# A change to a kernel

A Trainium2 kernel in Tile. Each change is traced through the code before it is run; then its result is given, and at the end why.

## The inputs

From the reference program:

~~~python
kernel_name = 'mk_prb_d1_jaxref_r4_a6d52a'
~~~

The reference program's inputs, by name, type and shape:

~~~text
L0_attn_x: float32 [1, 4096, 256]
L0_attn_Wq: float32 [256, 256]
L0_attn_bq: float32 [256]
L0_attn_Wk: float32 [256, 256]
L0_attn_bk: float32 [256]
L0_attn_Wv: float32 [256, 256]
L0_attn_bv: float32 [256]
L0_attn_Wo: float32 [256, 256]
L0_attn_bo: float32 [256]
L0_attn_gamma: float32 [256]
L0_attn_beta: float32 [256]
L0_attn_W1: float32 [256, 1024]
L0_attn_b1: float32 [1024]
L0_attn_W2: float32 [1024, 256]
L0_attn_b2: float32 [256]
L0_ffn_gate_w: float32 [8, 256]
L0_ffn_gate_b: float32 [8]
L0_ffn_up_w: float32 [8, 816, 256]
L0_ffn_up_b: float32 [8, 816]
L0_ffn_gp_w: float32 [8, 816, 256]
L0_ffn_gp_b: float32 [8, 816]
L0_ffn_down_w: float32 [8, 256, 816]
L0_ffn_down_b: float32 [8, 256]
~~~

## The kernel

This version passes the check below.

~~~python
from contextlib import ExitStack
import concourse.bass as bass
import concourse.tile as tile
from concourse import mybir
from concourse.masks import make_identity
from concourse._compat import with_exitstack
F32 = mybir.dt.float32
F16 = mybir.dt.float16
I32 = mybir.dt.int32
AF = mybir.ActivationFunctionType
ALU = mybir.AluOpType
AX = mybir.AxisListType
ET = mybir.EngineType
PSUM = bass.MemoryType.PSUM
P = 128
S = 4096
D = 256
DC = D // P
H = 8
DH = D // H
WIN = 64
F1 = 1024
FC1 = F1 // P
E = 8
FE = 816
FCE = -(-FE // P)
REM = FE % P
REM_UP = P // 2
FM = FE - REM
FCM = FM // P
NT = S // P
G = 512
NG = S // G
TG = G // P
B = 2 * P
TB = B // P
TILES = (2 * S - E) // P + E
PAIRS = 2 * S // B
SINGLES = TILES - PAIRS * TB
MOST = S // B
MAYBE_PAIRS = (PAIRS - 2, PAIRS - 1)
MAYBE_SINGLES = (0, 1, 2)
PAIR = [(u * TB, TB, u) for u in range(PAIRS)]
SINGLE = [(PAIRS * TB + k, 1, PAIRS + k) for k in range(SINGLES)]
UNITS = [u for u in PAIR if u[2] not in MAYBE_PAIRS]
for _n, _k in enumerate(k for k in range(SINGLES) if k not in MAYBE_SINGLES):
    UNITS.insert(4 * _n + 3, SINGLE[_k])
ALWAYS = len(UNITS)
MAYBE = [SINGLE[0], PAIR[PAIRS - 2], SINGLE[1], PAIR[PAIRS - 1], SINGLE[2]]
UNITS += MAYBE
BLOCKS = len(UNITS)
GW, UW, RW, BW = 0, DC * FM, 2 * DC * FM, 2 * DC * FM + DC * P
GU = BW + 2 * FCM + 1
DN = FCE * D + D
HQ = 4
AHEAD = 4
EPS = 1e-5
MASKED = -1e30
LOWEST = -3e38
@with_exitstack
def block_kernel(ctx: ExitStack, tc: tile.TileContext, a: dict, out: bass.AP):
    nc = tc.nc
    right = tc.default_side
    left = bass.opposite_side(right)
    def pool(stack, name, side=left, bufs=1, **kw):
        return stack.enter_context(
            tc.tile_pool(name=name, bufs=bufs, side=side, reuse_waits="tile", **kw)
        )
    const = pool(ctx, "const")
    small = pool(ctx, "small", bufs=3)
    wexp = pool(ctx, "wexp", bufs=2)
    dram = ctx.enter_context(tc.tile_pool(name="dram", bufs=1, space=bass.MemoryType.DRAM))
    psm = ctx.enter_context(tc.tile_pool(name="psm", bufs=7, space=PSUM))
    pso = ctx.enter_context(tc.tile_pool(name="pso", bufs=1, space=PSUM))
    xnd = dram.tile([S, D], F32, tag="xnd", name="xnd")
    x1d = dram.tile([S, D], F32, tag="x1d", name="x1d")
    done = dram.tile([TILES * P, D], F32, tag="done", name="done")
    def rows(table, at, n):
        return table[at * P : (at + n) * P, :].rearrange("(t p) d -> p t d", p=P)
    def bank(name):
        return psm.tile([P, G], F32, tag="bank", name=name)
    def halves(pb):
        return pb.rearrange("p (t n) -> p t n", t=2)
    ident = const.tile([P, P], F32, tag="ident", name="ident")
    make_identity(nc, ident)
    order = ctx.enter_context(ExitStack())
    order.enter_context(
        tc.manual_schedule(engines={ET.PE, ET.Activation, ET.DVE, ET.Pool, ET.SP})
    )
    def column(name, n, where=const):
        t = where.tile([P, n], F32, tag=name, name=name)
        nc.sync.dma_start(out=t, in_=a[name])
        return t
    def row(name, n=D, where=const):
        t = where.tile([P, n], F32, tag=name, name=name)
        nc.sync.dma_start(out=t, in_=a[name].partition_broadcast(P))
        return t
    def matrix(where, name, n, chunks):
        t = where.tile([P, chunks, n], F32, tag=name, name=name)
        nc.sync.dma_start(out=t, in_=a[name].rearrange("(c p) n -> p c n", p=P))
        return t
    slot = const.tile([P, 2, NT], I32, tag="slot", name="slot")
    share = const.tile([P, 2, NT], F32, tag="share", name="share")
    expert = const.tile([P, BLOCKS], I32, tag="expert", name="expert")
    token = const.tile([P, TILES], I32, tag="token", name="token")
    used = const.tile([P, len(MAYBE)], I32, tag="used", name="used")
    mv2 = const.tile([P, NT, 2], F32, tag="mv2", name="mv2")
    def bcast(ap, n, at):
        shape = list(ap.shape)
        shape.insert(at, n)
        return ap.unsqueeze(at).to_broadcast(shape)
    eps = const.tile([P, 1], F32, tag="eps", name="eps")
    nc.gpsimd.memset(eps, EPS)
    def root_of(mv, n, name):
        y = small.tile([P, n], F32, tag=f"y{n}", name=f"y_{name}")
        nc.scalar.activation(y, mv[:, :, 1], AF.Sqrt, bias=eps)
        return y
    def rstd_of(mv, y, n, name):
        nc.vector.reciprocal(y, y)
        yield
        t = small.tile([P, n], F32, tag=f"t{n}", name=f"t_{name}")
        nc.vector.tensor_tensor(t, y, y, ALU.mult)
        yield
        nc.vector.scalar_tensor_tensor(t, mv[:, :, 1], EPS, t, ALU.add, ALU.mult)
        yield
        nc.vector.tensor_scalar(t, t, -0.5, 1.5, ALU.mult, ALU.add)
        yield
        r = small.tile([P, n], F32, tag=f"r{n}", name=f"r_{name}")
        nc.vector.tensor_tensor(r, y, t, ALU.mult)
        yield r
    def moments(mv, x, name):
        st = small.tile([P, 6], F32, tag="st", name=f"st_{name}")
        nc.vector.bn_stats(st, x)
        nc.vector.bn_aggr(mv, st)
    def expert_of(b):
        column = UNITS[b][2]
        return expert[0:1, column : column + 1]
    def load_gu(b):
        e = nc.sync.value_load(expert_of(b), min_val=0, max_val=E - 1)
        w = wexp.tile([P, GU], F32, tag="wg", name=f"wg{b}")
        nc.sync.dma_start(
            out=w, in_=a["gate_up"][bass.ds(e, 1), :, :].rearrange("e p n -> p (e n)")
        )
        return w
    def load_down(b):
        e = nc.sync.value_load(expert_of(b), min_val=0, max_val=E - 1)
        w = wexp.tile([P, DN], F32, tag="wd", name=f"wd{b}")
        nc.sync.dma_start(out=w, in_=a["down"][bass.ds(e, 1), :, :].rearrange("e p n -> p (e n)"))
        return w
    att = ctx.enter_context(ExitStack())
    wqkv = pool(att, "wqkv", right)
    mask = wqkv.tile([P, 4, 2 * P], F32, tag="mask", name="mask")
    bqs = wqkv.tile([P, DC], F32, tag="bqs", name="bqs")
    xnT = wqkv.tile([P, DC, S + 2 * WIN], F32, tag="xnT", name="xnT")
    nc.gpsimd.memset(xnT[:, :, 0:WIN], 0.0)
    nc.gpsimd.memset(xnT[:, :, S + WIN :], 0.0)
    kv = pool(att, "kv", right)
    kts, qts, vts = {}, {}, {}
    def project(w, c, lo, n, name):
        pb = bank(f"{name}_{c}")
        for k in range(DC):
            nc.tensor.matmul(
                pb[:, 0:n],
                w[:, k, c * P : (c + 1) * P],
                xnT[:, k, lo : lo + n],
                start=(k == 0),
                stop=(k == DC - 1),
            )
        return pb
    def keys(g, c):
        list(keys_(g, c))
    def queries(g, c, early):
        list(queries_(g, c, early))
    def values(b, n, early):
        list(values_(b, n, early))
    def keys_(g, c):
        n = G if g < NG else P
        if g < NG and c == 0:
            kts[g] = kv.tile([P, DC, G + P], F32, tag="kt", name=f"kt{g}", bufs=AHEAD + 1)
        pb = project(Wk, c, g * G, n, f"k{g}")
        yield
        bias = bk[:, c : c + 1]
        if g < NG:
            nc.scalar.activation(kts[g][:, c, 0:G], pb, AF.Identity, bias=bias)
        if g > 0:
            nc.scalar.activation(kts[g - 1][:, c, G:], pb[:, 0:P], AF.Identity, bias=bias)
    def queries_(g, c, early):
        if c == 0:
            qts[g] = kv.tile([P, DC, G], F32, tag="qt", name=f"qt{g}", bufs=AHEAD)
        pb = project(Wq, c, WIN + g * G, G, f"q{g}")
        yield
        if early:
            nc.scalar.activation(
                qts[g][:, c, :],
                pb,
                AF.Identity,
                bias=bqs[:, c : c + 1],
                scale=float(DH) ** -0.5,
            )
        else:
            nc.vector.tensor_scalar(
                qts[g][:, c, :], pb, bq[:, c : c + 1], float(DH) ** -0.5, ALU.add, ALU.mult
            )
    def values_(b, n, early):
        vt = kv.tile([P, n, D], F32, tag=f"vt{n}", name=f"vt{b}", bufs=2 * AHEAD + 2 if n == 2 else 1)
        pb = halves(bank(f"v{b}"))
        for t in range(n):
            for k in range(DC):
                nc.tensor.matmul(
                    pb[:, t, :],
                    xnT[:, k, (b + t) * P : (b + t + 1) * P],
                    Wv[:, k, :],
                    start=(k == 0),
                    stop=(k == DC - 1),
                )
        for t in range(n):
            vts[b + t] = vt[:, t, :]
        yield
        if early:
            nc.scalar.copy(vt, pb[:, 0:n, :])
        else:
            nc.vector.tensor_copy(vt, pb[:, 0:n, :])
    def make_mask():
        nc.gpsimd.memset(mask, 0.0)
        for kind in range(4):
            def keep(base, step, channel, m=mask[:, kind, :]):
                nc.gpsimd.affine_select(
                    out=m,
                    in_=m,
                    compare_op=ALU.is_ge,
                    fill=MASKED,
                    base=base,
                    pattern=[[step, 2 * P]],
                    channel_multiplier=channel,
                )
            keep(0, 1, -1)
            keep(2 * WIN, -1, 1)
            if kind == 0:
                keep(-WIN, 1, 0)
            if kind == 3:
                keep(2 * P - WIN - 1, -1, 0)
    with ExitStack() as early:
        route = pool(early, "route")
        def cube(name, n=1):
            shape = [P, NT, E] if n == 1 else [P, n, NT, E]
            return route.tile(shape, F32, tag=name, name=name)
        def col(name, n=1):
            shape = [P, NT] if n == 1 else [P, n, NT]
            return route.tile(shape, F32, tag=name, name=name)
        warm = small.tile([P, 1], F32, tag="warm", name="warm")
        nc.scalar.activation(warm, eps, AF.Sqrt)
        def counted(name, pattern, base, channel, shape, dtype=F32):
            whole = route.tile([P] + shape, I32, tag=f"{name}_i", name=f"{name}_i")
            nc.gpsimd.iota(whole, pattern, base=base, channel_multiplier=channel)
            t = route.tile([P] + shape, dtype, tag=name, name=name)
            nc.gpsimd.tensor_copy(t, whole)
            return t
        idx = counted("idx", [[0, NT], [1, E]], -E, 0, [NT, E])
        PAD = NT // 2
        run = [
            route.tile([P, PAD + NT, E], F16, tag=f"run{k}", name=f"run{k}") for k in range(2)
        ]
        for k in range(2):
            nc.gpsimd.memset(run[k][:, 0:PAD, :], 0.0)
        below = route.tile([P, P], F16, tag="below", name="below")
        ones = route.tile([P, P], F16, tag="ones", name="ones")
        nc.gpsimd.memset(ones, 1.0)
        nc.gpsimd.memset(below, 1.0)
        nc.gpsimd.affine_select(
            out=below,
            in_=below,
            compare_op=ALU.is_gt,
            fill=0.0,
            base=0,
            pattern=[[1, P]],
            channel_multiplier=-1,
        )
        edge = counted("edge", [[P, 2], [B, MOST]], 0, 0, [2, MOST])
        ends = [
            route.tile([P, 2, E + E], F32, tag=f"ends{k}", name=f"ends{k}") for k in range(2)
        ]
        for k in range(2):
            nc.gpsimd.memset(ends[k][:, :, 0:E], 0.0)
        QT = NT // 2
        once = {n: counted(f"once{n}", [[1, n]], 0, 0, [n], F16) for n in (P, TILES)}
        number = counted("number", [[P, NT]], -S // 2, 1, [NT], F16)
        pair_i = route.tile([P, BLOCKS + 1], I32, tag="pair_i", name="pair_i")
        nc.gpsimd.iota(pair_i[:, 0:PAIRS], [[1, PAIRS]], base=0, channel_multiplier=0)
        nc.gpsimd.iota(
            pair_i[:, PAIRS:], [[1, (SINGLES + 1) // TB], [0, TB]], base=PAIRS, channel_multiplier=0
        )
        pair_no = route.tile([P, BLOCKS + 1], F32, tag="pair_no", name="pair_no")
        nc.gpsimd.tensor_copy(pair_no, pair_i)
        single_no = counted("single_no", [[-1, SINGLES]], SINGLES - 1, 0, [SINGLES])
        reach = route.tile([P, 2, len(MAYBE)], F32, tag="reach", name="reach")
        for n, (first, tiles, _) in enumerate(MAYBE):
            nc.gpsimd.memset(reach[:, 0, n : n + 1], float(first))
            nc.gpsimd.memset(reach[:, 1, n : n + 1], float(TILES - (first + tiles - 1)))
        lg = cube("lg")
        with ExitStack() as ln:
            xin = pool(ln, "xin", bufs=4)
            mvs, xs, xns, roots, scales = {}, {}, {}, {}, {}
            def load(g):
                xs[g] = xin.tile([P, TG, D], F32, tag="x", name=f"x{g}")
                nc.sync.dma_start(out=xs[g], in_=rows(a["x"], g * TG, TG))
            def scaling(g):
                r = None
                for r in rstd_of(mvs[g], roots[g], TG, f"a{g}"):
                    yield
                shift = small.tile([P, TG], F32, tag="shift", name=f"shift{g}")
                nc.vector.scalar_tensor_tensor(
                    shift, mvs[g][:, :, 0], -1.0, r, ALU.mult, ALU.mult
                )
                scales[g] = (r, shift)
            def stats(g):
                pieces = scaling(g - 1) if g > 0 else iter(())
                if g < NG:
                    mvs[g] = small.tile([P, TG, 2], F32, tag="mv", name=f"mv{g}")
                    sts = small.tile([P, TG, 6], F32, tag="sts", name=f"sts{g}")
                    for t in range(TG):
                        nc.vector.bn_stats(sts[:, t, :], xs[g][:, t, :])
                        if t > 0:
                            if t > 1:
                                next(pieces, None)
                            nc.vector.bn_aggr(mvs[g][:, t - 1, :], sts[:, t - 1, :])
                            next(pieces, None)
                    nc.vector.bn_aggr(mvs[g][:, TG - 1, :], sts[:, TG - 1, :])
                list(pieces)
            def root(g):
                roots[g] = root_of(mvs[g], TG, f"a{g}")
            def normal(g):
                r, shift = scales[g]
                xns[g] = xin.tile([P, TG, D], F32, tag="xn", name=f"xn{g}", bufs=3)
                mine = 0 if 0 < g < NG - 1 else 2
                for t in range(TG):
                    to, x, scale, add = (
                        xns[g][:, t, :],
                        xs[g][:, t, :],
                        r[:, t : t + 1],
                        shift[:, t : t + 1],
                    )
                    if t >= mine:
                        nc.gpsimd.tensor_scalar(to, x, scale, add, ALU.mult, ALU.add)
                    else:
                        nc.scalar.activation(to, x, AF.Identity, bias=add, scale=scale)
            def turn(g):
                for c in range(DC):
                    pt = bank(f"ptx{g}_{c}")
                    for t in range(TG):
                        nc.tensor.transpose(
                            pt[:, t * P : (t + 1) * P], xns[g][:, t, c * P : (c + 1) * P], ident
                        )
                    to = xnT[:, c, WIN + g * G : WIN + (g + 1) * G]
                    if c > 0 and g == NG - 1:
                        nc.vector.tensor_copy(to, pt)
                    else:
                        nc.scalar.copy(to, pt)
                nc.sync.dma_start(out=rows(xnd, g * TG, TG), in_=xns[g])
            pls = {}
            def logits(g):
                pls[g] = pl = bank(f"pl{g}")
                n = P // TG
                for c in range(DC):
                    for t in range(TG):
                        lo = WIN + g * G + t * P
                        nc.tensor.matmul(
                            pl[t * n : (t + 1) * n, 0:P],
                            gate_w[:, c, :],
                            xnT[:, c, lo : lo + P],
                            start=(c == 0),
                            stop=(c == DC - 1),
                        )
                lt = route.tile([P, P], F32, tag="lt", name=f"lt{g}", bufs=2)
                return lt
            def logits_by_token(g, lt):
                nc.tensor.transpose(pls[g][:, P : 2 * P], lt, ident)
            def add_bias(g):
                pl = pls.pop(g)
                nc.vector.tensor_tensor(
                    lg[:, g * TG : (g + 1) * TG, :],
                    pl[:, P : 2 * P].rearrange("p (t n) -> p t n", t=TG)[:, :, 0:E],
                    bcast(gate_b, TG, 1),
                    ALU.add,
                )
            def work():
                for g in range(AHEAD + 1):
                    for c in range(DC):
                        yield keys_(g, c)
                    if g == AHEAD:
                        break
                    for c in range(DC):
                        yield queries_(g, c, True)
                    if g == 0:
                        list(values_(0, 1, True))
                    for t in range(1, TG, 2):
                        yield values_(g * TG + t, 2, True)
            def deal(n):
                for _ in range(n):
                    list(next(todo))
            todo = work()
            lts = {}
            for g in range(4):
                load(g)
                if g == 0:
                    gate_w = matrix(const, "gate_w", P // TG, DC)
                    gate_b = row("gate_b", E)
                elif g == 1:
                    Wk, bk = matrix(wqkv, "Wk", D, DC), column("bk", DC)
                elif g == 2:
                    Wq, bq = matrix(wqkv, "Wq", D, DC), column("bq", DC)
            Wv, Wo = matrix(wqkv, "Wv", D, DC), matrix(wqkv, "Wo", D, DC)
            bv, bo = column("bv", DC, wqkv), row("bo", where=wqkv)
            copies = iter(())
            for g in range(NG + 3):
                if g <= NG:
                    stats(g)
                if g < NG:
                    root(g)
                if g > 2:
                    lt = lts.pop(g - 3)
                    if g - 3 < NG - 1:
                        nc.scalar.copy(lt, pls[g - 3][:, 0:P])
                    else:
                        nc.vector.tensor_copy(lt, pls[g - 3][:, 0:P])
                    list(copies)
                if 1 < g <= NG + 1:
                    turn(g - 2)
                if 0 < g <= NG:
                    normal(g - 1)
                    if g + 3 < NG:
                        load(g + 3)
                if g == 2:
                    nc.vector.tensor_scalar(bqs, bq, float(DH) ** -0.5, None, ALU.mult)
                if g > 2:
                    logits_by_token(g - 3, lt)
                if g > 3:
                    add_bias(g - 4)
                if 1 < g < NG:
                    copies = next(todo)
                    next(copies)
                if 1 < g <= NG + 1:
                    lts[g - 2] = logits(g - 2)
            deal(1)
            add_bias(NG - 1)
        onehot = pool(early, "onehot", bufs=2)
        def repeated(n):
            t = onehot.tile([P, n, QT], F16, tag=f"all{n}", name=f"all{n}", bufs=1)
            nc.gpsimd.tensor_copy(t, bcast(once[n], QT, 2))
            return t
        row_of, col_of = repeated(P), repeated(TILES)
        make_mask()
        def wide(t):
            return bcast(t, E, 2)
        hots = route.tile([P, 2, NT, E], F16, tag="hots", name="hots")
        def largest(k, values):
            most = col(f"most{k}")
            nc.vector.tensor_reduce(most, values, AX.X, ALU.max)
            equal = cube("equal")
            nc.vector.tensor_tensor(equal, values, wide(most), ALU.is_equal)
            nc.vector.tensor_tensor(equal, equal, idx, ALU.mult)
            first = col("first")
            nc.vector.tensor_reduce(first, equal, AX.X, ALU.min)
            nc.vector.tensor_tensor(hots[:, k], idx, wide(first), ALU.is_equal)
            return most
        m1 = largest(0, lg)
        rest = cube("rest")
        nc.vector.scalar_tensor_tensor(rest, hots[:, 0], LOWEST, lg, ALU.mult, ALU.add)
        largest(1, rest)
        both = run[0][:, PAD:, :]
        nc.vector.tensor_tensor(both, hots[:, 0], hots[:, 1], ALU.add)
        step, at = 1, 0
        while step < NT:
            nc.vector.tensor_tensor(
                run[1 - at][:, PAD:, :],
                run[at][:, PAD:, :],
                run[at][:, PAD - step : PAD + NT - step, :],
                ALU.add,
            )
            step, at = 2 * step, 1 - at
        upto = run[at]
        deal(4)
        count = bank("count")
        for k, m in enumerate((below, ones)):
            nc.tensor.matmul(
                count[:, k * E : (k + 1) * E], m, upto[:, PAD + NT - 1, :], start=True, stop=True
            )
        place = cube("place")
        nc.vector.tensor_tensor(place, hots[:, 0], hots[:, 1], ALU.add)
        nc.vector.tensor_tensor(place, upto[:, PAD:, :], place, ALU.subtract)
        sc = cube("sc")
        nc.vector.tensor_tensor(sc, lg, wide(m1), ALU.subtract)
        nc.scalar.activation(sc, sc, AF.Exp)
        counts = route.tile([P, 2, E], F32, tag="counts", name="counts")
        nc.vector.tensor_copy(counts, count[:, 0 : 2 * E].rearrange("p (k e) -> p k e", k=2))
        more = route.tile([P, 2, E, MOST], F32, tag="more", name="more")
        for k in range(2):
            nc.vector.tensor_tensor(
                more[:, k], bcast(counts[:, 1, :], MOST, 2), bcast(edge[:, k, :], E, 1), ALU.is_gt
            )
        nc.vector.tensor_reduce(ends[0][:, :, E:], more, AX.X, ALU.add)
        odd = route.tile([P, E], F32, tag="odd", name="odd")
        nc.vector.scalar_tensor_tensor(
            odd, ends[0][:, 1, E:], float(B), counts[:, 0, :], ALU.mult, ALU.subtract
        )
        step, at = 1, 0
        while step < E:
            nc.vector.tensor_tensor(
                ends[1 - at][:, :, E:],
                ends[at][:, :, E:],
                ends[at][:, :, E - step : 2 * E - step],
                ALU.add,
            )
            step, at = 2 * step, 1 - at
        pairs_before, pairs_to = (ends[at][:, 1, lo : lo + E] for lo in (E - 1, E))
        odds = route.tile([P, E + 1], F32, tag="odds", name="odds")
        nc.vector.tensor_tensor(
            odds, ends[at][:, 0, E - 1 :], ends[at][:, 1, E - 1 :], ALU.subtract
        )
        late = cube("late")
        nc.vector.tensor_tensor(late, place, bcast(odd, NT, 1), ALU.is_ge)
        base = route.tile([P, E], F32, tag="base", name="base")
        nc.vector.scalar_tensor_tensor(
            base, pairs_before, float(B), counts[:, 0, :], ALU.mult, ALU.add
        )
        jump = route.tile([P, E], F32, tag="jump", name="jump")
        nc.vector.tensor_scalar(
            jump, pairs_to, -float(B), float((TILES - 1) * P), ALU.mult, ALU.add
        )
        nc.vector.scalar_tensor_tensor(jump, odds[:, 0:E], -float(P), jump, ALU.mult, ALU.add)
        nc.vector.tensor_tensor(place, place, bcast(base, NT, 1), ALU.add)
        nc.vector.tensor_tensor(late, late, bcast(jump, NT, 1), ALU.mult)
        nc.vector.tensor_tensor(place, place, late, ALU.add)
        at_k = cube("at", 2)
        nc.vector.tensor_tensor(at_k, hots, bcast(place, 2, 1), ALU.mult)
        slot_f = col("slot_f", 2)
        nc.vector.tensor_reduce(slot_f, at_k, AX.X, ALU.add)
        nc.vector.tensor_copy(slot, slot_f)
        part = route.tile([P, 2, 2, NT], I32, tag="part", name="part")
        nc.vector.tensor_scalar(part[:, 0], slot, P - 1, None, ALU.bitwise_and)
        nc.vector.tensor_scalar(part[:, 1], slot, 7, None, ALU.arith_shift_right)
        part_f = route.tile([P, 2, 2, NT], F16, tag="part_f", name="part_f")
        nc.vector.tensor_copy(part_f, part)
        deal(5)
        found = bank("found")
        def ended(name, numbers, n, ends_at):
            t = route.tile([P, n, E - 1], F32, tag=name, name=name)
            nc.vector.tensor_tensor(
                t, bcast(numbers, E - 1, 2), bcast(ends_at, n, 1), ALU.is_ge
            )
            return t
        def experts():
            expert_f = route.tile([P, BLOCKS], F32, tag="expert_f", name="expert_f")
            of_odd = route.tile([P, SINGLES], F32, tag="of_odd", name="of_odd")
            paired = route.tile([P, SINGLES], F32, tag="paired", name="paired")
            pe = ended("pair_e", pair_no[:, 0:BLOCKS], BLOCKS, pairs_to[:, 0 : E - 1])
            oe = ended("odd_e", single_no, SINGLES, odds[:, 1:E])
            nc.vector.tensor_tensor(
                paired,
                pair_no[:, PAIRS:BLOCKS],
                pairs_to[:, E - 1 :].to_broadcast([P, SINGLES]),
                ALU.is_lt,
            )
            yield
            single_e = expert_f[:, PAIRS:]
            nc.vector.tensor_reduce(expert_f, pe, AX.X, ALU.add)
            nc.vector.tensor_reduce(of_odd, oe, AX.X, ALU.add)
            yield
            nc.vector.tensor_tensor(single_e, single_e, of_odd, ALU.subtract)
            yield
            nc.vector.tensor_tensor(single_e, single_e, paired, ALU.mult)
            yield
            nc.vector.tensor_tensor(single_e, single_e, of_odd, ALU.add)
            yield
            nc.vector.tensor_copy(expert, expert_f)
            gus[0], downs[0], gus[1] = load_gu(0), load_down(0), load_gu(1)
        gus, downs = {}, {}
        table = experts()
        for n in range(4):
            k, q = n // 2, slice(n % 2 * QT, (n % 2 + 1) * QT)
            in_row = onehot.tile([P, P, QT], F16, tag="in_row", name=f"in_row{n}")
            nc.vector.tensor_tensor(
                in_row, row_of, bcast(part_f[:, 0, k, q], P, 1), ALU.is_equal
            )
            next(table, None)
            in_col = onehot.tile([P, TILES, QT], F16, tag="in_col", name=f"in_col{n}")
            nc.vector.tensor_tensor(
                in_col, col_of, bcast(part_f[:, 1, k, q], TILES, 1), ALU.is_equal
            )
            next(table, None)
            nc.vector.tensor_tensor(in_col, in_col, bcast(number[:, q], TILES, 1), ALU.mult)
            for i in range(QT):
                nc.tensor.matmul(
                    found[:, 0:TILES],
                    in_row[:, :, i],
                    in_col[:, :, i],
                    start=(n == 0 and i == 0),
                    stop=(n == 3 and i == QT - 1),
                )
            if n < 3:
                deal(1)
        z = col("z")
        nc.vector.tensor_reduce(z, sc, AX.X, ALU.add)
        nc.vector.reciprocal(z, z)
        nc.vector.tensor_tensor(sc, sc, wide(z), ALU.mult)
        of_k = cube("of", 2)
        nc.vector.tensor_tensor(of_k, hots, bcast(sc, 2, 1), ALU.mult)
        nc.vector.tensor_scalar(token, found[:, 0:TILES], float(S // 2), None, ALU.add)
        for made in todo:
            list(made)
        paired_tiles = route.tile([P, 1], F32, tag="paired_tiles", name="paired_tiles")
        nc.vector.tensor_scalar(paired_tiles, pairs_to[:, E - 1 :], float(TB), None, ALU.mult)
        taken = route.tile([P, 2, len(MAYBE)], F32, tag="taken", name="taken")
        for k, there in enumerate((paired_tiles, odds[:, E:])):
            nc.vector.tensor_tensor(
                taken[:, k],
                reach[:, k],
                there.to_broadcast([P, len(MAYBE)]),
                ALU.is_le if k else ALU.is_lt,
            )
        nc.vector.tensor_tensor(used, taken[:, 0], taken[:, 1], ALU.max)
        nc.vector.tensor_reduce(share, of_k, AX.X, ALU.add)
        tot = col("tot")
        nc.vector.tensor_tensor(tot, share[:, 0, :], share[:, 1, :], ALU.add)
        nc.vector.tensor_scalar(tot, tot, 1e-20, None, ALU.add)
        nc.vector.reciprocal(tot, tot)
        nc.vector.tensor_tensor(share, share, bcast(tot, 2, 1), ALU.mult)
    he = pool(ctx, "he", bufs=2)
    sp = pool(att, "sp", right, bufs=2)
    def gather(b):
        x = he.tile([P, TB, D], F32, tag="xs", name=f"xs{b}", bufs=3)
        at, n, _ = UNITS[b]
        for t in range(n):
            i = at + t
            nc.gpsimd.indirect_dma_start(
                out=x[:, t, :],
                out_offset=None,
                in_=xnd,
                in_offset=bass.IndirectOffsetOnAxis(ap=token[:, i : i + 1], axis=0),
            )
        return x
    def turned(b, x):
        pt = halves(bank(f"pts{b}"))
        n = UNITS[b][1]
        for c in range(DC):
            for t in range(n):
                nc.tensor.transpose(
                    pt[:, c, t * P : (t + 1) * P], x[:, t, c * P : (c + 1) * P], ident
                )
        xT = he.tile([P, DC, B], F32, tag="xsT", name=f"xsT{b}")
        copy = nc.vector.tensor_copy if b else nc.scalar.copy
        copy(xT[:, :, 0 : n * P], pt[:, :, 0 : n * P])
        return xT[:, :, 0 : n * P]
    def chunk_of(f, w, xT, hT, pb, gs):
        for k, at in enumerate((GW, UW)):
            for c in range(DC):
                lo = at + c * FM + f * P
                nc.tensor.matmul(
                    pb[:, k, :],
                    w[:, lo : lo + P],
                    xT[:, c, :],
                    start=(c == 0),
                    stop=(c == DC - 1),
                )
        gb, ub = BW + f, BW + FCM + f
        nc.scalar.activation(gs, pb[:, 0, :], AF.Identity, bias=w[:, gb : gb + 1])
        nc.vector.scalar_tensor_tensor(
            hT[:, f, :], pb[:, 1, :], w[:, ub : ub + 1], gs, ALU.add, ALU.mult
        )
    def rest_of(w, xT, hT, pb, gs):
        for c in range(DC):
            lo = RW + c * P
            nc.tensor.matmul(
                pb[:, 0, :], w[:, lo : lo + P], xT[:, c, :], start=(c == 0), stop=(c == DC - 1)
            )
        g, u, at = slice(0, REM), slice(REM_UP, REM_UP + REM), BW + 2 * FCM
        nc.scalar.activation(gs[u, :], pb[g, 0, :], AF.Identity, bias=w[g, at : at + 1])
        nc.vector.scalar_tensor_tensor(
            hT[u, FCM, :], pb[u, 0, :], w[u, at : at + 1], gs[u, :], ALU.add, ALU.mult
        )
    def glu(b, f, w, xT, hT):
        n = UNITS[b][1] * P
        pb = halves(bank(f"gu{b}_{f}"))[:, :, 0:n]
        gs = he.tile([P, B], F32, tag="gs", name=f"gs{b}_{f}", bufs=3)[:, 0:n]
        chunk_of(f, w, xT, hT, pb, gs)
    def glu_rest(b, w, xT, hT):
        n = UNITS[b][1] * P
        pb = halves(bank(f"gr{b}"))[:, :, 0:n]
        gs = he.tile([P, B], F32, tag="gs", name=f"gr{b}", bufs=3)[:, 0:n]
        rest_of(w, xT, hT, pb, gs)
    def silu(hT, lo, hi, on=slice(0, P)):
        nc.scalar.activation(hT[on, lo:hi, :], hT[on, lo:hi, :], AF.Silu)
    def results(pd, n, w, hT, order):
        for t in range(n):
            for k, f in enumerate(order):
                nc.tensor.matmul(
                    pd[:, t, :],
                    hT[:, f, t * P : (t + 1) * P],
                    w[:, f * D : (f + 1) * D],
                    start=(k == 0),
                    stop=(k == FCE - 1),
                )
    def down(b, w, hT):
        at, n, _ = UNITS[b]
        pd = halves(bank(f"pe{b}"))[:, 0:n, :]
        results(pd, n, w, hT, range(FCE))
        y = he.tile([P, TB, D], F32, tag="y", name=f"y{b}")[:, 0:n, :]
        nc.vector.tensor_tensor(y, pd, bcast(w[:, FCE * D :], n, 1), ALU.add)
        nc.sync.dma_start(out=rows(done, at, n), in_=y)
    def whole(b, w, wd, xT, hT, banks, gss, y):
        at, n, _ = UNITS[b]
        n_in = n * P
        for k, f in enumerate([FCM] + list(range(FCM))):
            pb = halves(banks[k % 3])[:, :, 0:n_in]
            gs = gss[k % 3][:, 0:n_in]
            if f == FCM:
                rest_of(w, xT, hT, pb, gs)
            else:
                chunk_of(f, w, xT, hT, pb, gs)
            if f == FCM:
                silu(hT, FCM, FCE, slice(REM_UP, REM_UP + REM))
            elif f % 2:
                silu(hT, f - 1, f + 1)
        pd = halves(banks[3])[:, 0:n, :]
        results(pd, n, wd, hT, [FCM] + list(range(FCM)))
        nc.vector.tensor_tensor(y[:, 0:n, :], pd, bcast(wd[:, FCE * D :], n, 1), ALU.add)
        nc.sync.dma_start(out=rows(done, at, n), in_=y[:, 0:n, :])
    def scores(i, hq):
        g = i // TG
        ps = [halves(bank(f"ps{i}_{hq}_{hh}")) for hh in range(HQ)]
        for j in range(2):
            lo = (i + j) % TG * P
            for hh in range(HQ):
                r = slice(hh * DH, (hh + 1) * DH)
                nc.tensor.matmul(
                    ps[hh][:, j, :],
                    qts[g][r, hq, lo : lo + P],
                    kts[g][r, hq, lo : lo + 2 * P],
                    start=True,
                    stop=True,
                )
        kind = 0 if i == 0 else 2 if i == NT - 2 else 1
        pr = sp.tile([P, HQ, 2, 2 * P], F32, tag="pr", name=f"pr{i}_{hq}", bufs=1)
        nm = sp.tile([P, 2, HQ], F32, tag="nm", name=f"nm{i}_{hq}")
        sums = sp.tile([P, 2, HQ], F32, tag="sums", name=f"sums{i}_{hq}")
        for hh in range(HQ):
            for j in range(2):
                nc.vector.tensor_tensor_reduce(
                    out=pr[:, hh, j, :],
                    in0=ps[hh][:, j, :],
                    in1=mask[:, kind + j, :],
                    scale=-1.0,
                    scalar=-LOWEST,
                    op0=ALU.add,
                    op1=ALU.min,
                    accum_out=nm[:, j, hh : hh + 1],
                )
        return pr, nm, sums
    def exps(pr, nm, sums, lo, hi):
        for n in range(lo, hi):
            hh, j = n // 2, n % 2
            nc.scalar.activation(
                pr[:, hh, j, :],
                pr[:, hh, j, :],
                AF.Exp,
                bias=nm[:, j, hh : hh + 1],
                scale=-1.0,
                accum_out=sums[:, j, hh : hh + 1],
            )
    def scale(i, hq, pr, sums):
        rec = sp.tile([P, 2, HQ], F32, tag="rec", name=f"rec{i}_{hq}")
        nc.vector.reciprocal(rec, sums)
        for j in range(2):
            for hh in range(HQ):
                nc.vector.tensor_scalar(
                    pr[:, hh, j, :], pr[:, hh, j, :], rec[:, j, hh : hh + 1], None, ALU.mult
                )
    def flip(i, hq, j, pr):
        prT = []
        for k in range(2):
            pb = bank(f"pT{i}_{hq}_{j}{k}")
            for hh in range(HQ):
                nc.tensor.transpose(
                    pb[:, hh * P : (hh + 1) * P], pr[:, hh, j, k * P : (k + 1) * P], ident
                )
            t = sp.tile([P, G], F32, tag="prT", name=f"prT{i}_{hq}_{j}{k}", bufs=4)
            if k:
                nc.vector.tensor_copy(t, pb)
            else:
                nc.scalar.copy(t, pb)
            prT.append(t)
        return prT
    def weigh(i, hq, j, prT, po):
        for k in range(2):
            for hh in range(HQ):
                h = hq * HQ + hh
                nc.tensor.matmul(
                    po[hh * DH : (hh + 1) * DH, j, hq, :],
                    vts[i + j + k][:, h * DH : (h + 1) * DH],
                    prT[k][:, hh * P : (hh + 1) * P],
                    start=(k == 0),
                    stop=(k == 1),
                )
    def outputs(i, j, po):
        oT = sp.tile([P, DC, P], F32, tag="oT", name=f"oT{i + j}")
        for c in range(DC):
            nc.scalar.activation(
                oT[:, c, :], po[:, j, c, :], AF.Identity, bias=bv[:, c : c + 1]
            )
        return oT
    def residual(i):
        res = sp.tile([P, 2, D], F32, tag="res", name=f"res{i}")
        nc.sync.dma_start(out=res, in_=rows(xnd, i, 2))
        nc.gpsimd.tensor_tensor(res, res, bcast(bo, 2, 1), ALU.add)
        return res
    def closing(i, oTs, res):
        pw = halves(bank(f"wo{i}"))
        for j in range(2):
            for c in range(DC):
                nc.tensor.matmul(
                    pw[:, j, :], oTs[j][:, c, :], Wo[:, c, :], start=(c == 0), stop=(c == DC - 1)
                )
        nc.vector.tensor_tensor(res, pw, res, ALU.add)
        for j in range(2):
            moments(mv2[:, i + j, :], res[:, j, :], f"b{i + j}")
        nc.sync.dma_start(out=rows(x1d, i, 2), in_=res)
    def second_norm(g):
        acc = accp.tile([P, TG, D], F32, tag="acc", name=f"acc{g}")
        nc.sync.dma_start(out=acc, in_=rows(a["x"], g * TG, TG))
        nc.gpsimd.tensor_tensor(acc, acc, bcast(b2, TG, 1), ALU.add)
        x2 = accp.tile([P, TG, D], F32, tag="x2", name=f"x2_{g}", bufs=2)
        nc.sync.dma_start(out=x2, in_=rows(x1d, g * TG, TG))
        for t in range(TG):
            i = g * TG + t
            nc.vector.tensor_scalar(
                x2[:, t, :],
                x2[:, t, :],
                mv2[:, i, 0:1],
                r2[:, i : i + 1],
                ALU.subtract,
                ALU.mult,
            )
        nc.vector.tensor_tensor(x2, x2, bcast(gamma, TG, 1), ALU.mult)
        nc.gpsimd.tensor_tensor(x2, x2, bcast(beta, TG, 1), ALU.add)
        nc.gpsimd.tensor_tensor(acc, acc, x2, ALU.add)
        return acc, x2
    def turned2(g, x2):
        x2T = hf.tile([P, DC, G], F32, tag="x2T", name=f"x2T{g}")
        for c in range(DC):
            pt = bank(f"pt2_{g}_{c}")
            for t in range(TG):
                nc.tensor.transpose(
                    pt[:, t * P : (t + 1) * P], x2[:, t, c * P : (c + 1) * P], ident
                )
            nc.vector.tensor_copy(x2T[:, c, :], pt)
        return x2T
    def hidden(g, x2T):
        hT = hf.tile([P, FC1, G], F32, tag="hf", name=f"hf{g}")
        for f in range(FC1):
            ph = bank(f"ph{g}_{f}")
            for c in range(DC):
                nc.tensor.matmul(
                    ph,
                    W1[:, c, f * P : (f + 1) * P],
                    x2T[:, c, :],
                    start=(c == 0),
                    stop=(c == DC - 1),
                )
            nc.scalar.activation(hT[:, f, :], ph, AF.Gelu, bias=b1[:, f : f + 1])
        return hT
    def picked(g):
        ys = []
        for i in range(g * TG, (g + 1) * TG):
            for k in range(2):
                y = got.tile([P, D], F32, tag="got", name=f"got{i}_{k}")
                nc.gpsimd.indirect_dma_start(
                    out=y,
                    out_offset=None,
                    in_=done,
                    in_offset=bass.IndirectOffsetOnAxis(ap=slot[:, k, i : i + 1], axis=0),
                )
                ys.append(y)
        return ys
    def combined(g, acc, ys):
        for n, y in enumerate(ys):
            t, k = n // 2, n % 2
            i = g * TG + t
            nc.vector.scalar_tensor_tensor(
                acc[:, t, :], y, share[:, k, i : i + 1], acc[:, t, :], ALU.mult, ALU.add
            )
    def second(g, acc, hT):
        for t in range(0, TG, 2):
            pd = halves(bank(f"pd{g}_{t}"))
            for u in range(2):
                for f in range(FC1):
                    nc.tensor.matmul(
                        pd[:, u, :],
                        hT[:, f, (t + u) * P : (t + u + 1) * P],
                        W2[:, f, :],
                        start=(f == 0),
                        stop=(f == FC1 - 1),
                    )
            nc.vector.tensor_tensor(acc[:, t : t + 2, :], pd, acc[:, t : t + 2, :], ALU.add)
            yield t
    def store(g, t, n, acc):
        nc.sync.dma_start(out=rows(out, g * TG + t, n), in_=acc[:, t : t + n, :])
    xs = {b: gather(b) for b in range(2)}
    hTs = [he.tile([P, FCE, B], F32, tag=f"hT{k}", name=f"hT{k}", bufs=1) for k in range(2)]
    for k in range(2):
        nc.gpsimd.memset(hTs[k][:, FCM, :], 0.0)
    bounds = [u[0] for u in MAYBE] + [u[0] + u[1] for u in MAYBE]
    lo, n = min(bounds), max(bounds) - min(bounds)
    nc.sync.dma_start(out=rows(done, lo, n), in_=bcast(hTs[0][:, FCM, :], n, 1))
    res = {0: residual(0)}
    xT = {}
    pos, oTs = {}, {}
    x2s = {}
    STEPS = NT
    flags = []
    for b in range(ALWAYS):
        i, hq = b // 2 * 2, b % 2
        attends = b < STEPS
        hT = hTs[b % 2][:, :, 0 : UNITS[b][1] * P]
        def chunk(f):
            glu(b, f, gus[b], xT[b], hT)
        if b + 2 < BLOCKS:
            xs[b + 2] = gather(b + 2)
        if attends:
            pr, nm, sums = scores(i, hq)
        if b == 0:
            xT[0] = turned(0, xs.pop(0))
        if attends:
            exps(pr, nm, sums, 0, 3)
        chunk(0)
        if attends:
            exps(pr, nm, sums, 3, 6)
        chunk(1)
        if attends:
            exps(pr, nm, sums, 6, 8)
        if hq == 0 and i - 2 in res:
            closing(i - 2, oTs.pop(i - 2), res.pop(i - 2))
            if i < STEPS:
                res[i] = residual(i)
        if attends:
            scale(i, hq, pr, sums)
        if b == STEPS:
            att.close()
            wf = pool(ctx, "wf", right)
            hf = pool(ctx, "hf", right, bufs=2)
            accp = pool(ctx, "accp", right, bufs=4)
            got = pool(ctx, "got", right, bufs=8)
            W1, W2 = matrix(wf, "W1", F1, DC), matrix(wf, "W2", D, FC1)
            b1 = column("b1", FC1, wf)
            gamma, beta, b2 = (row(n, D, wf) for n in ("gamma", "beta", "b2"))
        if b == STEPS + 1:
            *_, r2 = rstd_of(mv2, root_of(mv2, NT, "b"), NT, "b")
            x2s[0] = second_norm(0)
        if b > 0:
            down(b - 1, downs.pop(b - 1), hTs[(b - 1) % 2])
        if b + 1 < BLOCKS:
            downs[b + 1] = load_down(b + 1)
            xT[b + 1] = turned(b + 1, xs.pop(b + 1))
        g = b // TG
        if attends and g + AHEAD <= NG:
            ahead = g + AHEAD
            if b % TG == 0 and g > 0:
                for c in range(DC):
                    keys(ahead, c)
            elif ahead < NG and b % TG == 1:
                values(ahead * TG + 1, 2, False)
            elif ahead < NG and b % TG == 2:
                values(ahead * TG + 3, 2, False)
            elif ahead < NG and b % TG == 3:
                for c in range(DC):
                    queries(ahead, c, False)
        chunk(2)
        if attends:
            if hq == 0:
                pos[i] = pso.tile([P, 2, DC, P], F32, tag="po", name=f"po{i}")
            prT0 = flip(i, hq, 0, pr)
        chunk(3)
        silu(hT, 0, 2)
        if attends:
            prT1 = flip(i, hq, 1, pr)
        chunk(4)
        n = b - (ALWAYS - len(MAYBE))
        if n >= 0:
            flags.append(nc.values_load(used[0:1, n : n + 1], min_val=0, max_val=1))
        chunk(5)
        silu(hT, 2, 4)
        glu_rest(b, gus[b], xT[b], hT)
        silu(hT, 4, FCM)
        silu(hT, FCM, FCE, slice(REM_UP, REM_UP + REM))
        if attends:
            for j, prT in enumerate((prT0, prT1)):
                weigh(i, hq, j, prT, pos[i])
            if hq == 1:
                oTs[i] = [outputs(i, j, pos[i]) for j in range(2)]
        if b + 2 < BLOCKS:
            gus[b + 2] = load_gu(b + 2)
    down(ALWAYS - 1, downs.pop(ALWAYS - 1), hTs[(ALWAYS - 1) % 2])
    for b in range(ALWAYS, BLOCKS):
        n = UNITS[b][1]
        if b + 1 < BLOCKS:
            downs[b + 1] = load_down(b + 1)
        if b + 2 < BLOCKS:
            xs[b + 2] = gather(b + 2)
        if b + 1 < BLOCKS:
            xT[b + 1] = turned(b + 1, xs.pop(b + 1))
        if b == STEPS + 4:
            x2s[1] = second_norm(1)
        banks = [bank(f"whole{b}_{k}") for k in range(4)]
        gss = [he.tile([P, B], F32, tag="gs", name=f"gs{b}_{k}", bufs=3) for k in range(3)]
        y = he.tile([P, TB, D], F32, tag="y", name=f"y{b}")
        with tc.If(flags[b - ALWAYS] > 0):
            whole(b, gus[b], downs[b], xT[b], hTs[b % 2][:, :, 0 : n * P], banks, gss, y)
        if b + 2 < BLOCKS:
            gus[b + 2] = load_gu(b + 2)
    x2T = turned2(0, x2s[0][1])
    before = None
    for g in range(NG):
        hT = hidden(g, x2T)
        if g + 1 < NG:
            x2T = turned2(g + 1, x2s[g + 1][1])
        if g + 2 < NG:
            x2s[g + 2] = second_norm(g + 2)
        if g > 0:
            acc = x2s.pop(g - 1)[0]
            list(second(g - 1, acc, before))
            combined(g - 1, acc, ys)
            store(g - 1, 0, TG, acc)
        before = hT
        ys = picked(g)
    acc = x2s.pop(NG - 1)[0]
    combined(NG - 1, acc, ys)
    for t in second(NG - 1, acc, before):
        store(NG - 1, t, 2, acc)
def kernel(**inputs):
    import numpy as np
    import concourse.bacc as bacc
    from concourse.bass_utils import run_bass_kernel_spmd
    v = {k.replace("L0_attn_", "").replace("L0_ffn_", ""): np.asarray(x) for k, x in inputs.items()}
    def chunks(b, n):
        b = b.reshape(-1, n)
        b = np.pad(b, ((0, 0), (0, -n % P)))
        return b.reshape(-1, P).T
    def rows(m, n):
        m = np.pad(m, ((0, 0), (0, -m.shape[1] % P), (0, 0)))
        return m.reshape(E, -1, P, n).transpose(0, 2, 1, 3).reshape(E, P, -1)
    def rest(up, gate):
        m = np.zeros((E, P, up.shape[-1]), np.float32)
        m[:, REM_UP : REM_UP + REM] = up[:, FM:]
        if gate is not None:
            m[:, :REM] = gate[:, FM:]
        return m
    gate_up = np.concatenate(
        [
            rows(v["gp_w"][:, :FM].transpose(0, 2, 1), FM),
            rows(v["up_w"][:, :FM].transpose(0, 2, 1), FM),
            rows(rest(v["up_w"], v["gp_w"]).transpose(0, 2, 1), P),
            rows(v["gp_b"][:, :FM, None], 1),
            rows(v["up_b"][:, :FM, None], 1),
            rest(v["up_b"][:, :, None], v["gp_b"][:, :, None]),
        ],
        axis=2,
    )
    down = v["down_w"].transpose(0, 2, 1)
    down = np.concatenate(
        [
            rows(down[:, :FM], D),
            rest(down, None),
            np.broadcast_to(v["down_b"][:, None, :], (E, P, D)),
        ],
        axis=2,
    )
    laid = {
        "x": v["x"].reshape(S, D),
        "Wq": v["Wq"],
        "Wk": v["Wk"],
        "Wv": v["Wv"],
        "Wo": v["Wo"],
        "W1": v["W1"],
        "W2": v["W2"],
        "bq": chunks(v["bq"], D),
        "bk": chunks(v["bk"], D),
        "bv": chunks(v["bv"], D),
        "bo": v["bo"],
        "gamma": v["gamma"],
        "beta": v["beta"],
        "b1": chunks(v["b1"], F1),
        "b2": v["b2"],
        "gate_w": np.pad(v["gate_w"].T, ((0, 0), (0, P // TG - E))),
        "gate_b": v["gate_b"],
        "gate_up": gate_up,
        "down": down,
    }
    nc = bacc.Bacc("TRN2", target_bir_lowering=False, num_devices=1)
    arrays, args = {}, {}
    for name, x in laid.items():
        x = np.ascontiguousarray(x)
        arrays[f"in_{name}"] = x
        args[name] = nc.dram_tensor(
            f"in_{name}", x.shape, mybir.dt.from_np(x.dtype), kind="ExternalInput"
        ).ap()
    out = nc.dram_tensor("out_0", (S, D), F32, kind="ExternalOutput").ap()
    with tile.TileContext(nc) as tc:
        block_kernel(tc, args, out)
    r = run_bass_kernel_spmd(nc, [arrays], core_ids=[0])
    return r.results[0]["out_0"].reshape(1, S, D)
~~~

## The check

Each version is built for the chip and then run in the instruction-level simulator with its race detector on. The run must end, and the outputs must be finite and agree with the reference within bounds. A version can fail by a data race, a semaphore race, a deadlock, NaN or inf, wrong values, a read of memory that it has not written, or a refusal by the build. The simulator fills memory that was never written with NaN and refuses most reads of bytes that still belong to an earlier tile. Tile gives a tile its slot at its first write; tiles of one tag take their slots in the order in which the code first writes them, while other ready work may be reordered; a deadlock over slots is found when the kernel is built. The race detector takes semaphore waits and drains, with what follows from them, as order. Queue order serves between TensorE's matmuls and transposes, except in the row-tile case below; on another engine it does not order a compute instruction's write after an earlier compute instruction's read, whatever the distance. It also counts as data races, when nothing orders them, two engines on one PSUM bank and 32-partition quadrant, reads included; two matmuls from different row tiles of one tiling mode into one bank and quadrant; and two Pool instructions in which different Q7 cores both read or both write the same 16 partitions, the cores being counted from each operand's start partition. A wait on an engine's compute instruction covers its earlier compute instructions. Most reads of SBUF or PSUM bytes last written under another tensor's name are refused, padding included.

## Change 1, to the kernel above

~~~diff
--- before.py
+++ after.py
@@ -707,7 +707,7 @@
         nc.vector.tensor_tensor(y, pd, bcast(w[:, FCE * D :], n, 1), ALU.add)
         nc.sync.dma_start(out=rows(done, at, n), in_=y)
     def whole(b, w, wd, xT, hT, banks, gss, y):
-        at, n, _ = UNITS[b]
+        _, n, _ = UNITS[b]
         n_in = n * P
         for k, f in enumerate([FCM] + list(range(FCM))):
             pb = halves(banks[k % 3])[:, :, 0:n_in]
@@ -723,7 +723,6 @@
         pd = halves(banks[3])[:, 0:n, :]
         results(pd, n, wd, hT, [FCM] + list(range(FCM)))
         nc.vector.tensor_tensor(y[:, 0:n, :], pd, bcast(wd[:, FCE * D :], n, 1), ALU.add)
-        nc.sync.dma_start(out=rows(done, at, n), in_=y[:, 0:n, :])
     def scores(i, hq):
         g = i // TG
         ps = [halves(bank(f"ps{i}_{hq}_{hh}")) for hh in range(HQ)]
@@ -907,15 +906,22 @@
     hTs = [he.tile([P, FCE, B], F32, tag=f"hT{k}", name=f"hT{k}", bufs=1) for k in range(2)]
     for k in range(2):
         nc.gpsimd.memset(hTs[k][:, FCM, :], 0.0)
-    bounds = [u[0] for u in MAYBE] + [u[0] + u[1] for u in MAYBE]
-    lo, n = min(bounds), max(bounds) - min(bounds)
-    nc.sync.dma_start(out=rows(done, lo, n), in_=bcast(hTs[0][:, FCM, :], n, 1))
     res = {0: residual(0)}
     xT = {}
     pos, oTs = {}, {}
     x2s = {}
     STEPS = NT
-    flags = []
+    flags = {}
+    def load_unit(b, gate_up, down_too):
+        if b >= BLOCKS:
+            return
+        with ExitStack() as where:
+            if b in flags:
+                where.enter_context(tc.If(flags[b] > 0))
+            if gate_up:
+                gus[b] = load_gu(b)
+            if down_too:
+                downs[b] = load_down(b)
     for b in range(ALWAYS):
         i, hq = b // 2 * 2, b % 2
         attends = b < STEPS
@@ -956,8 +962,8 @@
             x2s[0] = second_norm(0)
         if b > 0:
             down(b - 1, downs.pop(b - 1), hTs[(b - 1) % 2])
+        load_unit(b + 1, False, True)
         if b + 1 < BLOCKS:
-            downs[b + 1] = load_down(b + 1)
             xT[b + 1] = turned(b + 1, xs.pop(b + 1))
         g = b // TG
         if attends and g + AHEAD <= NG:
@@ -984,7 +990,7 @@
         chunk(4)
         n = b - (ALWAYS - len(MAYBE))
         if n >= 0:
-            flags.append(nc.values_load(used[0:1, n : n + 1], min_val=0, max_val=1))
+            flags[ALWAYS + n] = nc.values_load(used[0:1, n : n + 1], min_val=0, max_val=1)
         chunk(5)
         silu(hT, 2, 4)
         glu_rest(b, gus[b], xT[b], hT)
@@ -995,26 +1001,24 @@
                 weigh(i, hq, j, prT, pos[i])
             if hq == 1:
                 oTs[i] = [outputs(i, j, pos[i]) for j in range(2)]
-        if b + 2 < BLOCKS:
-            gus[b + 2] = load_gu(b + 2)
+        load_unit(b + 2, True, False)
     down(ALWAYS - 1, downs.pop(ALWAYS - 1), hTs[(ALWAYS - 1) % 2])
+    load_unit(ALWAYS + 1, False, True)
     for b in range(ALWAYS, BLOCKS):
-        n = UNITS[b][1]
-        if b + 1 < BLOCKS:
-            downs[b + 1] = load_down(b + 1)
+        at, n, _ = UNITS[b]
         if b + 2 < BLOCKS:
             xs[b + 2] = gather(b + 2)
         if b + 1 < BLOCKS:
             xT[b + 1] = turned(b + 1, xs.pop(b + 1))
-        if b == STEPS + 4:
-            x2s[1] = second_norm(1)
         banks = [bank(f"whole{b}_{k}") for k in range(4)]
         gss = [he.tile([P, B], F32, tag="gs", name=f"gs{b}_{k}", bufs=3) for k in range(3)]
         y = he.tile([P, TB, D], F32, tag="y", name=f"y{b}")
-        with tc.If(flags[b - ALWAYS] > 0):
+        nc.gpsimd.memset(y[:, 0:n, :], 0.0)
+        with tc.If(flags[b] > 0):
             whole(b, gus[b], downs[b], xT[b], hTs[b % 2][:, :, 0 : n * P], banks, gss, y)
-        if b + 2 < BLOCKS:
-            gus[b + 2] = load_gu(b + 2)
+        load_unit(b + 2, True, True)
+        nc.sync.dma_start(out=rows(done, at, n), in_=y[:, 0:n, :])
+    x2s[1] = second_norm(1)
     x2T = turned2(0, x2s[0][1])
     before = None
     for g in range(NG):
~~~

### Trace

1. The diff, hunk by hunk.
   - `whole` drops its closing `dma_start` into `done`. It still writes `y[:, 0:n, :]`.
   - The one-time zero fill of `done` rows from `hTs[0]` goes. It covered tiles `lo` to `lo+n`.
   - `flags` becomes a dict. `load_unit` wraps `load_gu`/`load_down` (tags `wg`, `wd`, 2 slots each) in `tc.If(flags[b] > 0)` when the flag exists.
   - In the main loop the `downs[b+1]` and `gus[b+2]` loads go through `load_unit`.
   - The flag of column `n` is stored under `ALWAYS + n`.
   - After the main loop comes `load_unit(ALWAYS + 1, False, True)`.
   - In the tail loop `y` gets a Pool memset before the If. The store of `y` moves after it, outside. Both weight loads of `b+2` follow the If, before the store.
   - `second_norm(1)` moves from `b == STEPS + 4` to after the tail loop.

2. Constants. TILES = 8184//128 + 8 = 63 + 8 = 71. PAIRS = 32 and SINGLES = 7. UNITS holds 30 pairs and 4 singles, so ALWAYS = 34, with 5 maybes, BLOCKS = 39 and STEPS = 32. Tail units are 34 = (64,1), 35 = (60,2), 36 = (65,1), 37 = (62,2), 38 = (66,1).

3. Is each flag set before a load tests it? `n = b - 29`, so b=29 sets flags[34] and b=33 sets flags[38]. The first maybe load is gate-up 34 at the end of b=32, and flags[34] dates from b=29. Down 34 comes at b=33. Gate-up 35 comes at the end of b=33, with flags[35] from b=30. Down 35 follows the loop. Units 36 to 38 find flags 36 to 38. No maybe unit misses its flag and no lower unit has one.

4. Is every weight loaded exactly once? Before the loop: gus 0 and 1, downs 0. At b=0: downs[1], gus[2]. At b=16: downs[17], gus[18]. At b=33: downs[34], gus[35]. Then downs[35]. Tail b=34 loads both of 36, b=35 both of 37, b=36 both of 38. At b=37 and b=38 the early `return` fires. `whole(b, gus[b], downs[b], ...)` finds keys 34 to 38.

5. Slots of `wd`. Down 34 is first written after `down(32)`, taking the slot of 32. Down 35 comes after `down(33)`, taking 33's. Down 36 takes 34's after `whole(34)`. For `wg`, 34 takes 32's slot after `glu_rest(32)`, 35 takes 33's, and 36 takes 34's after `whole(34)`. Every reuse waits on readers earlier in the code, so these engines, all under `manual_schedule` in code order, have no cycle over the weights.

6. Could `whole` read weights that were never loaded? The load of unit b and the compute of unit b both test `flags[b] > 0`, the same value from the same `used` column. If 0, neither runs; if 1, both do. The tile is created and written inside one If and read inside another. Banks, `gs` and `y` in the passing code were also first written in an If, though their `tile()` call stood outside. Whether `tile()` itself may stand inside an If is not decided by a printed line, and the Trainium skill does not say. It remains an uncertainty rather than a finding.

7. `value_load` inside the If is an SP read of `expert[0:1, column]`. `expert` has 39 columns, and indices 32, 30, 33, 31, 34 are in range. It was written by `tensor_copy(expert, expert_f)` long before. The SP DMA is an ordinary HBM-to-SBUF copy, legal under any branch.

8. Coverage of `done`. The old fill ran from lo = 60 to 67, seven tiles. The new unconditional stores write 64, 60–61, 65, 62–63 and 66: the same seven. Tiles 67 to 70 belong to always singles. So `picked`, through `slot`, reads only written rows, and the stores precede it in code with a dependency on the `done` tile.

9. Is `y` fully written before its store? The memset covers `y[:, 0:n, :]`, the store reads exactly that range, and for n=1 the second half is never read. The memset is fp32 in SBUF, legal on Pool. When the branch runs, the Vector write replaces the zeros and must follow the Pool memset; Tile tracks that write-after-write.

10. When the branch is skipped, does the store still wait for the memset? The store's latest writer in code is the Vector add inside the If, which then does not execute. If dependency tracking kept only that writer, the Pool memset would be unordered with the SP store. Tile makes all semaphores and must treat an If as possibly skipped. The printed lines do not show it dropping the older writer, so no failure follows, but this is the riskiest new access.

11. Slots of `y`, 2 of them. y34's memset waits for the store of y32, issued in `down(32)` at b=33. y35 waits for y33's store, in `down(33)` before the tail. y36's memset waits for y34's store, which SP issues after the gated load of 36. That load waits for `whole(34)` readers. `whole(34)` waits on y34's memset, xT34 and the weights of 34, all earlier. The chain points backwards only. Pool's gathers at b=36 precede the memset and need `xs` slots freed by earlier `turned` calls.

12. PSUM: 7 banks of tag `bank`. Each tail trip still uses one for `turned` and four for `whole`, with rotation unchanged. The moved `second_norm(1)` uses no bank.

13. `second_norm(1)` later: `acc` has 4 slots and `x2` has 2, so tiles 0 and 1 fit. `turned2(0)` follows, and `turned2(1)` at g=0 finds x2s[1]. `second_norm(2)` takes x2's slot 0 after `turned2(0)`. `r2`, `gamma`, `beta` and `b2` were set at b=32 and 33. `r2` is a `small` tile with 3 slots, and nothing afterwards uses that tag (`r32`).

14. Removed waits: the fill read `hTs[0][:, FCM, :]` before unit 0 wrote there, and with it gone only a wait disappears. The rows outside REM_UP.. in chunk FCM are still zeroed by the memset of `hTs[k]`, which stays.

15. Weighing. No wrong index, uncovered row, cyclic slot wait or illegal operand was found. The riskiest new access is the store of `y` after a possibly skipped write, closed by `nc.gpsimd.memset(y[:, 0:n, :], 0.0)` if Tile carries that dependency across the If. Second is the weight tile created under one If and read under another with the same flag. The forecast is a pass, with a race over `y` or a build refusal as the remaining risks.

Verdict before the run: it passes the check (chance of passing: 66 in 100).

### Result

The version passed the check.

## Why change 1 passed

A near version read memory that it had not written, or went out of bounds:

~~~text
RuntimeError: Attempt to read data for sbuf tensor y34_8183 (id: 965) accessed memory that's potentially conflicting with
  - y32_8047 (line 706, id: 949)
~~~

From that version to this one:

~~~diff
--- before.py
+++ after.py
@@ -1014,4 +1014,5 @@
         gss = [he.tile([P, B], F32, tag="gs", name=f"gs{b}_{k}", bufs=3) for k in range(3)]
         y = he.tile([P, TB, D], F32, tag="y", name=f"y{b}")
+        nc.gpsimd.memset(y[:, 0:n, :], 0.0)
         with tc.If(flags[b] > 0):
             whole(b, gus[b], downs[b], xT[b], hTs[b % 2][:, :, 0 : n * P], banks, gss, y)
~~~

The easiest place to break was the store of `y`, which now stands outside `tc.If(flags[b] > 0)`. `whole` fills `y` only when the branch is taken, while `nc.sync.dma_start(out=rows(done, at, n), in_=y[:, 0:n, :])` always reads it. Tag `y` has two slots, so y34 takes the bytes of y32. The line that keeps this right is `nc.gpsimd.memset(y[:, 0:n, :], 0.0)`, which writes exactly the range stored, under the new name, on either path.

The near version differs only by that line. Its message refuses a read of `y34_8183` over bytes of `y32_8047`; the branch for unit 34 was likely skipped. The deciding rule comes from the check's description and the message: most reads of bytes still belonging to an earlier tile are refused.

Before the change, store and write of `y` shared the If, and the fill from `hTs[0]` covered tiles 60 to 66. The five new stores cover the same seven tiles. Each weight tile is loaded and used under the same flag, and each flag is read before its first test. On a chip the near version would likely write stale rows into tiles that no `slot` names (not run).

The trace in hindsight. Step 9 decided it: it matched the memset to the stored range. It did not name the stale y32 bytes as what a skipped branch exposes, though step 11 gave y34 the slot freed by y32. Step 12 is false: "Each tail trip still uses one for `turned` and four for `whole`" fails for unit 38, where `b + 1 < BLOCKS` is 39 < 39, so that trip takes four banks. The pass settles for the build and simulator step 6's doubt about creating a tile inside an If, and shows no race from step 10's doubt in this run. Both had been left open as Tile behaviour that no printed line decides.

To carry over. When a store moves out of a conditional block whose body is the only writer of its source tile, check that on every path, the skipped one included, at least the stored range is written under that tile's name before the store, as the unconditional memset before the block does here.
